# A change to a kernel

A Trainium2 kernel in raw Bass. Each change is traced through the code before it is run; then its result is given, and at the end why.

## The inputs

From the reference program:

~~~python
kernel_name = 'mk_perceiver_d1_seqx_r4_9c0083'
~~~

The reference program's inputs, by name, type and shape:

~~~text
x: float32 [2, 256, 256]
ctx_1024: float32 [2, 4096, 256]
L0_xattn_w_q: float32 [256, 1024]
L0_xattn_w_k: float32 [256, 1024]
L0_xattn_w_v: float32 [256, 1024]
L0_xattn_w_o: float32 [1024, 256]
L0_attn_Wq: float32 [256, 1024]
L0_attn_Wkv: float32 [256, 2048]
L0_attn_Wo: float32 [1024, 256]
L0_attn_pre_proj: float32 [16, 16]
L0_attn_post_proj: float32 [16, 16]
L0_attn_mem_k: float32 [16, 16, 64]
L0_attn_mem_v: float32 [16, 16, 64]
L0_ffn_w_gate: float32 [768, 256]
L0_ffn_w_up: float32 [768, 256]
L0_ffn_w_down: float32 [256, 768]
~~~

## The kernel

This version passes the check below. Parts that the changes do not touch are left out, as marked.

~~~python
from contextlib import ExitStack
import concourse.bass as bass
from concourse import mybir
F32 = mybir.dt.float32
F32R = mybir.dt.float32r
ALU = mybir.AluOpType
ACT = mybir.ActivationFunctionType
X = mybir.AxisListType.X
P = 128
BATCH, SEQ, D = 2, 256, 256
CTX = 4096
HEADS, DH = 16, 64
INNER = HEADS * DH
TOK_TILES = BATCH * SEQ // P
QT = SEQ // P
DC = D // P
PAIRS = HEADS // 2
SCALE = DH ** -0.5
EPS = 1e-5
class Resources:
    def __init__(self, nc, stack):
        self.nc, self.stack = nc, stack
    def sbuf(self, name, shape, dtype=F32):
        return self.stack.enter_context(self.nc.sbuf_tensor(name, shape, dtype))
    def psum(self, name, shape, dtype=F32):
        return self.stack.enter_context(self.nc.psum_tensor(name, shape, dtype))
    def sem(self, name):
        return self.stack.enter_context(self.nc.semaphore(name))
def wait_past(eng, sem, value):
    if not isinstance(value, int) or value > 0:
        eng.wait_ge(sem, value)
NORMALISED = 3 * TOK_TILES
# ... lines 33 to 46 left out
def invert_std(pool, moments, power, chain, inverse_std):
    pool.memset(power[:, :], -0.5).then_inc(inverse_std, 1)
    pool.wait_ge(chain, 2 * TOK_TILES)
    pool.tensor_scalar(moments[:, :, 1], moments[:, :, 1], EPS, None, ALU.add).then_inc(inverse_std, 1)
    pool.wait_ge(inverse_std, 2)
    pool.tensor_tensor(moments[:, :, 1], moments[:, :, 1], power[:, :], ALU.pow).then_inc(inverse_std, 1)
def cross_attention(nc, x, ctx_in, w_q, w_k, w_v, w_o, x_res, ident):
    CHUNK = 512
    STEPS = CTX // CHUNK
    KT = CHUNK // P
    LOAD = 4
    LOADS = CTX // P // LOAD
    HALF = CTX // P // 2
    PAIR = 2 * DH
    V_TILES = HALF // STEPS
    A, B = 0, 1
    with ExitStack() as stack:
# ... lines 64 to 99 left out
        SLOTS = 1 + len(more_rows)
# ... lines 101 to 128 left out
        max_chain = r.sem("max_chain")
        maxT_made = r.sem("maxT_made")
        max_ready = r.sem("max_ready")
        scores_made = r.sem("scores_made")
        exp_done = r.sem("exp_done")
        sum_done = r.sem("sum_done")
        fold_done = r.sem("fold_done")
        pv_done = r.sem("pv_done")
        den_made = r.sem("den_made")
        recip_done = r.sem("recip_done")
        outT_ready = r.sem("outT_ready")
        y_made = r.sem("y_made")
        y_added = r.sem("y_added")
        def v_before(b, i):
            return b * (PAIRS + 1) * STEPS + (0 if is_first(i) else (i + 1) * STEPS)
        def v_pieces(b, i, parity, j):
            for_next = not (isinstance(i, int) and i == PAIRS - 1)
            if is_first(i):
                return [(2 * j, parity, for_next), (2 * j + 1, 1 - parity, False)]
            return [(j, parity, for_next)]
        def v_bank(m):
            return (v_ps, out_ps)[m % 2]
        def slot_of(n):
            slots = [m % SLOTS if m < LOADS else 0 for m in range(n + 1)]
            return slots[n], slots[:n].count(slots[n])
        def rows_of(n):
            slot = slot_of(n)[0]
            return ctx_rows[:, :, :] if slot == 0 else more_rows[slot - 1]
        def load_before(n):
            return max(m for m in range(n) if slot_of(m)[0] == slot_of(n)[0])
        def pairs_of_batch(eng, b, body):
            body(b * PAIRS, b, 0, 0)
            with eng.Fori(0, PAIRS // 2 - 2) as k:
                for parity in (1, 0):
                    i = k * 2 + (2 - parity)
                    body(b * PAIRS + i, b, i, parity)
            for i in range(PAIRS - 3, PAIRS):
                body(b * PAIRS + i, b, i, i % 2)
        def context_banks(n):
            return [k_ps[c][:, :] if n >= LOADS else scores[n % 2][:, c, :] for c in range(DC)]
        def context_high(act, n):
            act.wait_ge(ctxT_made, n + 1)
            for c, bank in enumerate(context_banks(n)):
                act.activation(ctxT_hi[:, c, n % LOADS * CHUNK:(n % LOADS + 1) * CHUNK], bank, ACT.Copy
                               ).then_inc(ctx_high, 1)
        def context_low(dve, n):
            keys = slice(n % LOADS * CHUNK, (n % LOADS + 1) * CHUNK)
            for c, bank in enumerate(context_banks(n)):
                dve.wait_ge(ctx_high, DC * n + c + 1)
                dve.tensor_tensor(ctxT_lo[:, c, keys], bank, ctxT_hi[:, c, keys].bitcast(F32), ALU.subtract
                                  ).then_inc(ctx_low, 1)
        def next_group(b, i, j):
            last_pair = isinstance(i, int) and i == PAIRS - 1 and b < BATCH - 1
            return (b + 1) * LOADS + j - 1 if last_pair and j > 0 else None
        def is_first(it):
            return isinstance(it, int) and it == 0
        def stays_in_batch(i):
            return not (isinstance(i, int) and i == PAIRS - 1)
        def last_batch(b, i):
            return b - 1 if is_first(i) else b
        x_tiles = x.rearrange("b (t p) d -> p (b t) d", p=P)
        ctx_tiles = ctx_in.rearrange("b (p t) d -> b p t d", p=P)
        block = stack.enter_context(nc.Block())
        @block.sync
        def _(sp):
            def load_weights(i):
                widths = (PAIR, PAIR, PAIR if isinstance(i, int) and i == PAIRS - 1 else 2 * PAIR)
                for n, (w, width) in enumerate(zip((w_q, w_k, w_v), widths)):
                    sp.dma_start(w_raw[:, :, n * PAIR:n * PAIR + width],
                                 w[:, bass.ds(i * PAIR, width)].rearrange("(c p) n -> p c n", p=P)
                                 ).then_inc(w_loaded, 16)
            sp.dma_start(x_res[:, :, :], x_tiles).then_inc(x_loaded, 16)
            for b in range(BATCH):
                for n in range(b * LOADS, (b + 1) * LOADS):
                    slot, before = slot_of(n)
                    if before > 0:
                        sp.wait_ge(ctxT_made, load_before(n) + 1)
                    tiles = slice(n % LOADS * LOAD, (n % LOADS + 1) * LOAD)
                    sp.dma_start(rows_of(n), ctx_tiles[b, :, tiles, :]).then_inc(ctx_loaded[slot], 16)
                    if n == SLOTS - 1:
                        load_weights(0)
                def body(it, b, i, parity):
                    wait_past(sp, w_low, it)
                    wait_past(sp, wq_copied, it)
                    if not is_first(it):
                        load_weights(i)
                    wait_past(sp, y_made, it)
                    sp.dma_start(wo_pair[:, :], w_o[bass.ds(i * P, P), :]).then_inc(wo_loaded, 16)
                pairs_of_batch(sp, b, body)
        @block.gpsimd
        def _(pool):
            pool.memset(ident[:, :], 0.0).then_inc(ident_made, 1)
            pool.wait_ge(ident_made, 1)
            pool.affine_select(out=ident[:, :], in_=ident[:, :], compare_op=ALU.not_equal, fill=1.0, base=0,
                               pattern=[[-1, P]], channel_multiplier=1).then_inc(ident_made, 1)
            pool.memset(ones[:, :], 1.0).then_inc(consts_ready, 1)
            pool.memset(neg_max[:, :, :], 0.0).then_inc(consts_ready, 1)
            invert_std(pool, moments, power, norm_chain, inverse_std)
            pool.wait_ge(norm_chain, NORMALISED)
            pool.memset(k_ones[DH:P, A, :].bitcast(F32), 0.0).then_inc(consts_ready, 1)
            pool.wait_ge(consts_ready, 3)
            pool.memset(k_ones[0:DH, B, :].bitcast(F32), 0.0).then_inc(consts_ready, 1)
            pool.wait_ge(consts_ready, 4)
            pool.memset(k_ones[0:1, B, :].bitcast(F32), 1.0).then_inc(consts_ready, 1)
            def body(it, b, i, parity):
                pool.wait_ge(w_high, it + 1)
                pool.tensor_tensor(w_lo[:, :, :], w_raw[:, :, PAIR:], w_hi[:, :, :].bitcast(F32),
                                   ALU.subtract).then_inc(w_low, 1)
                pool.wait_ge(w_low, it + 1)
                for j in range(STEPS):
                    keys = slice(j * CHUNK, (j + 1) * CHUNK)
                    pool.wait_ge(k_staged, STEPS * it + j + 1)
                    pool.wait_ge(k_high, 2 * (STEPS * it + j) + 2)
                    staged = k_staged_rows[j % 2]
                    pool.tensor_tensor(k_split[DH:P, A, keys], staged[0:DH], k_split[0:DH, A, keys].bitcast(F32),
                                       ALU.subtract).then_inc(k_low, 1)
                    pool.tensor_tensor(k_split[0:DH, B, keys], staged[DH:P], k_split[DH:P, B, keys].bitcast(F32),
                                       ALU.subtract).then_inc(k_low, 1)
                pool.wait_ge(k_low, 2 * STEPS * (it + 1))
            pool.wait_ge(consts_ready, 5)
            for b in range(BATCH):
                pairs_of_batch(pool, b, body)
        @block.scalar
        def _(act):
            def split_weights(it, b, i):
                act.wait_ge(w_loaded, 48 * it + 48)
                wait_past(act, v_made, v_before(b, i))
                act.activation(w_hi[:, :, :], w_raw[:, :, PAIR:], ACT.Copy).then_inc(w_high, 1)
                act.activation(wq_pair[:, :, :], w_raw[:, :, 0:PAIR], ACT.Copy).then_inc(wq_copied, 1)
            def copy_v(b, i, parity, j):
                for m, half, for_next in v_pieces(b, i, parity, j):
                    act.wait_ge(v_made, v_before(b, i) + m + 1)
                    src = v_bank(m)[:, :].rearrange("p (t d) -> p t d", t=V_TILES)
                    tiles = slice(j * V_TILES, (j + 1) * V_TILES)
                    if for_next:
                        act.activation(v_far[:, parity, tiles, :], src[:, :, PAIR:2 * PAIR], ACT.Copy)
                    own = v_near[:, tiles, :] if half == parity else v_far[:, half, tiles, :]
                    act.activation(own, src[:, :, 0:PAIR], ACT.Copy).then_inc(v_copied, 1)
            def high_queries(it):
                act.wait_ge(q_made, it + 1)
                for h in (A, B):
                    for half in (0, DH):
                        act.activation(q_twice[half:half + DH, h, :], v_ps[h * DH:(h + 1) * DH, 0:SEQ],
                                       ACT.Copy).then_inc(q_high, 1)
            def high_keys(it, j):
                keys = slice(j * CHUNK, (j + 1) * CHUNK)
                act.wait_ge(k_made, STEPS * it + j + 1)
                ps = k_ps[j % 2]
                act.activation(k_split[0:DH, A, keys], ps[0:DH, :], ACT.Copy).then_inc(k_high, 1)
                act.activation(k_split[DH:P, B, keys], ps[DH:P, :], ACT.Copy).then_inc(k_high, 1)
            def stage_keys(it, j):
                if j >= 2:
                    act.wait_ge(k_low, 2 * (STEPS * it + j - 1))
                elif not is_first(it):
                    act.wait_ge(sum_done, 2 * STEPS * it - 2)
                    act.wait_ge(pv_done, STEPS * it - 1)
                act.activation(k_staged_rows[j % 2], k_ps[j % 2][:, :], ACT.Copy).then_inc(k_staged, 1)
            def body(it, b, i, parity):
                if is_first(i):
                    if b > 0:
                        split_weights(it, b, i)
                    high_queries(it)
                for j in range(STEPS + 1):
                    if j < STEPS:
                        keys = slice(j * CHUNK, (j + 1) * CHUNK)
                        if j > 0 or is_first(i):
                            high_keys(it, j)
                        stage_keys(it, j)
                    if j > 0:
                        keys = slice((j - 1) * CHUNK, j * CHUNK)
                        act.wait_ge(k_high, 2 * (STEPS * it + j))
                        act.activation(k_ones[0:DH, A, keys], k_split[0:DH, A, keys].bitcast(F32), ACT.Copy
                                       ).then_inc(k_copied, 1)
                        act.activation(k_ones[DH:P, B, keys], k_split[DH:P, B, keys].bitcast(F32), ACT.Copy
                                       ).then_inc(k_copied, 1)
                    if j > 3:
                        copy_v(b, i, parity, j - 4)
                copy_v(b, i, parity, STEPS - 3)
                copy_v(b, i, parity, STEPS - 2)
                act.wait_ge(maxT_made, it + 1)
                act.activation(q_low_max[DH:P, A, :], k_ps[0][DH:P, 0:SEQ], ACT.Copy).then_inc(max_ready, 1)
                for j in range(STEPS):
                    for h in (A, B):
                        n = 2 * (STEPS * it + j) + h
                        act.wait_ge(scores_made, n + 1)
                        if j == 0 and h == A:
                            act.wait_ge(k_low, 2 * STEPS * (it + 1))
                        if j >= 2 or not is_first(it):
                            act.wait_ge(sum_done, n - 3)
                            act.wait_ge(pv_done, STEPS * it + j - 1)
                        act.activation(probs[:, j % 2, h, :], flat_scores[h], ACT.Exp, scale=SCALE
                                       ).then_inc(exp_done, 1)
                    if j == 0:
                        copy_v(b, i, parity, STEPS - 1)
                    if j == 3 and stays_in_batch(i):
                        split_weights(it + 1, b, i + 1)
                    if next_group(b, i, j) is not None:
                        context_high(act, next_group(b, i, j))
                if stays_in_batch(i):
                    high_queries(it + 1)
                    high_keys(it + 1, 0)
                if next_group(b, i, STEPS) is not None:
                    context_high(act, next_group(b, i, STEPS))
            for b in range(BATCH):
                if b == 0:
                    for n in range(LOADS):
                        context_high(act, n)
                        if n == LOADS - 3:
                            split_weights(0, 0, 0)
                    act.wait_ge(consts_ready, 5)
                    act.activation(k_ones[DH:DH + 1, A, :], ones[DH:DH + 1, 0:1].to_broadcast([1, CTX]), ACT.Copy
                                   ).then_inc(ones_a, 1)
                pairs_of_batch(act, b, body)
        @block.vector
        def _(dve):
            dve.wait_ge(x_loaded, 16)
            normalise_rows(dve, x_res, xn, stats, moments, norm_chain, inverse_std)
            def divide(before):
                dve.wait_ge(den_made, before + 1)
                dve.reciprocal(recip, out_ps[:, 0:SEQ]).then_inc(recip_done, 1)
                dve.wait_ge(recip_done, before + 1)
                wait_past(dve, y_made, before)
                dve.tensor_tensor(outT[:, :], out_ps[:, SEQ:2 * SEQ], recip, ALU.mult).then_inc(outT_ready, 1)
            def add_output(before, b):
                dve.wait_ge(y_made, before + 1)
                dst = x_res[:, b * QT:(b + 1) * QT, :]
                dve.tensor_tensor(dst, dst, out_ps[:, :].rearrange("p (t d) -> p t d", t=QT), ALU.add
                                  ).then_inc(y_added, 1)
            def body(it, b, i, parity):
                def low_queries():
                    dve.wait_ge(q_high, 4 * it + 4)
                    dve.tensor_tensor(q_low_max[0:DH, A, :], v_ps[0:DH, 0:SEQ], q_twice[0:DH, A, :].bitcast(F32),
                                      ALU.subtract).then_inc(q_low, 1)
                    dve.tensor_tensor(q_low_max[DH:P, B, :], v_ps[DH:P, 0:SEQ], q_twice[DH:P, B, :].bitcast(F32),
                                      ALU.subtract).then_inc(q_low, 1)
                for j in range(STEPS + 1):
                    if j == 1 and not is_first(it):
                        divide(it - 1)
                    if j > 0:
                        for h in (A, B):
                            dve.wait_ge(pre_made, 2 * (STEPS * it + j - 1) + h + 1)
                            dve.tensor_reduce(step_max[:, :, 1 - h, j - 1], scores[h][:, :, :], X, ALU.max
                                              ).then_inc(max_done, 1)
                    if j == 2:
                        low_queries()
                    if j == 3 and not is_first(it):
                        add_output(it - 1, last_batch(b, i))
                dve.wait_ge(max_done, 2 * STEPS * (it + 1))
                dve.tensor_reduce(row_max[:, :, :], step_max[:, :, :, :], X, ALU.max).then_inc(max_chain, 1)
                dve.wait_ge(max_chain, 2 * it + 1)
                if is_first(it):
                    dve.wait_ge(consts_ready, 2)
                dve.tensor_scalar(neg_max[:, :, 0:P:DH], row_max[:, :, :], -1.0, None, ALU.mult
                                  ).then_inc(max_chain, 1)
                dve.wait_ge(maxT_made, it + 1)
                dve.tensor_copy(q_low_max[0:DH, B, :], k_ps[0][0:DH, 0:SEQ]).then_inc(max_ready, 1)
                for j in range(STEPS):
                    for h in (A, B):
                        n = 2 * (STEPS * it + j) + h
                        dve.wait_ge(exp_done, n + 1)
                        if j == 0:
                            dve.tensor_copy(prob_sum[:, h, :], probs[:, 0, h, :]).then_inc(sum_done, 1)
                        else:
                            dve.wait_ge(sum_done, n - 1)
                            dve.tensor_tensor(prob_sum[:, h, :], prob_sum[:, h, :], probs[:, j % 2, h, :], ALU.add
                                              ).then_inc(sum_done, 1)
                    if next_group(b, i, j) is not None:
                        context_low(dve, next_group(b, i, j))
                dve.wait_ge(sum_done, 2 * STEPS * (it + 1))
                half = KT * SEQ // 2
                dve.tensor_tensor(prob_sum[:, :, 0:half], prob_sum[:, :, 0:half], prob_sum[:, :, half:2 * half],
                                  ALU.add).then_inc(fold_done, 1)
                dve.wait_ge(fold_done, 2 * it + 1)
                dve.tensor_tensor(prob_sum[:, :, 0:SEQ], prob_sum[:, :, 0:SEQ], prob_sum[:, :, SEQ:2 * SEQ],
                                  ALU.add).then_inc(fold_done, 1)
                if next_group(b, i, STEPS) is not None:
                    context_low(dve, next_group(b, i, STEPS))
            for b in range(BATCH):
                for n in range(LOADS if b == 0 else 0):
                    context_low(dve, n)
                    if n == 3:
                        for c in range(DC):
                            dve.wait_ge(xT_made, c + 1)
                            dve.tensor_copy(xnT[:, c, :], k_ps[c][:, :]).then_inc(xT_copied, 1)
                pairs_of_batch(dve, b, body)
            divide(BATCH * PAIRS - 1)
            add_output(BATCH * PAIRS - 1, BATCH - 1)
        @block.tensor
        def _(pe):
            mm = pe.matmul
            pe.wait_ge(ident_made, 2)
            def transpose_context(n):
                slot, before = slot_of(n)
                pe.wait_ge(ctx_loaded[slot], 16 * (before + 1))
                if n >= LOADS:
                    pe.wait_ge(ctx_low, DC * n)
                elif n >= 2:
                    pe.wait_ge(ctx_low, DC * (n - 1))
                for t in range(LOAD):
                    for c in range(DC):
                        last = pe.transpose(context_banks(n)[c][:, t * P:(t + 1) * P],
                                            rows_of(n)[:, t, c * P:(c + 1) * P], ident[:, :])
                last.then_inc(ctxT_made, 1)
            def transpose_x():
                pe.wait_ge(norm_chain, NORMALISED)
                for c in range(DC):
                    for t in range(TOK_TILES):
                        last = pe.transpose(k_ps[c][:, t * P:(t + 1) * P], xn[:, t, c * P:(c + 1) * P], ident[:, :])
                    last.then_inc(xT_made, 1)
            def project_q(it, b):
                pe.wait_ge(wq_copied, it + 1)
                for c in range(DC):
                    last = mm(v_ps[:, 0:SEQ], wq_pair[:, c, :], xnT[:, c, b * SEQ:(b + 1) * SEQ],
                              start=(c == 0), stop=(c == DC - 1))
                last.then_inc(q_made, 1)
            def passes_of():
                return [(w, s, c) for w, s in ((w_hi, ctxT_lo), (w_lo, ctxT_hi), (w_hi, ctxT_hi)) for c in range(DC)]
            def project_k(it, j):
                passes = passes_of()
                for n, (w, s, c) in enumerate(passes):
                    last = mm(k_ps[j % 2][:, :], w[:, c, 0:PAIR], s[:, c, j * CHUNK:(j + 1) * CHUNK],
                              start=(n == 0), stop=(n == len(passes) - 1))
                last.then_inc(k_made, 1)
            def project_v(it, b, i, parity, j, tiles=None):
                passes = passes_of()
                pieces = v_pieces(b, i, parity, j)
                todo = [(piece, t) for piece in pieces for t in range(V_TILES)]
                if tiles is not None:
                    todo = todo[len(todo) // 2:] if tiles else todo[:len(todo) // 2]
                for (m, half, for_next), t in todo:
                    if t == 0 and m == 0:
                        pe.wait_ge(q_low, 2 * it + 2)
                    elif t == 0 and m == 1:
                        wait_past(pe, y_added, it)
                    elif t == 0:
                        pe.wait_ge(v_copied, v_before(b, i) + m - 1)
                    width = 2 * PAIR if for_next else PAIR
                    tile = half * HALF + j * V_TILES + t
                    for n, (w, s, c) in enumerate(passes):
                        last = mm(v_bank(m)[:, t * 2 * PAIR:t * 2 * PAIR + width], s[:, c, tile * P:(tile + 1) * P],
                                  w[:, c, PAIR:PAIR + width], start=(n == 0), stop=(n == len(passes) - 1))
                    if t == V_TILES - 1:
                        last.then_inc(v_made, 1)
            def scores_for_max(it, j):
                keys = slice(j * CHUNK, (j + 1) * CHUNK)
                for h in (A, B):
                    pe.wait_ge(k_low, 2 * (STEPS * it + j) + h + 1)
                    if j > 0:
                        pe.wait_ge(max_done, 2 * (STEPS * it + j - 1) + h + 1)
                    else:
                        wait_past(pe, exp_done, 2 * STEPS * it)
                    for qt in range(QT):
                        last = mm(scores[h][:, qt, :], q_twice[:, h, qt * P:(qt + 1) * P], k_split[:, h, keys],
                                  start=True, stop=True)
                    last.then_inc(pre_made, 1)
            def scores_by_keys(it, j, h):
                if j > 0:
                    pe.wait_ge(exp_done, 2 * (STEPS * it + j - 1) + h + 1)
                for t in range(KT):
                    keys = slice((j * KT + t) * P, (j * KT + t + 1) * P)
                    out = flat_scores[h][:, t * SEQ:(t + 1) * SEQ]
                    mm(out, k_split[:, h, keys], q_twice[:, h, :], start=True, stop=False)
                    last = mm(out, k_ones[:, h, keys], q_low_max[:, h, :], start=False, stop=True)
                last.then_inc(scores_made, 1)
            def product_with_v(it, b, i, parity, j):
                if j == 0:
                    pe.wait_ge(v_copied, v_before(b, i) + len(v_pieces(b, i, parity, 0)) * STEPS)
                pe.wait_ge(exp_done, 2 * (STEPS * it + j) + 2)
                for t in range(KT):
                    half, tile = (j * KT + t) // HALF, (j * KT + t) % HALF
                    v = v_near[:, tile, :] if half == parity else v_far[:, 1 - parity, tile, :]
                    for h in (A, B):
                        last = mm(out_ps[h * DH:(h + 1) * DH, SEQ:2 * SEQ], v[:, h * DH:(h + 1) * DH],
                                  probs[:, j % 2, h, t * SEQ:(t + 1) * SEQ],
                                  start=(j == 0 and t == 0), stop=(j == STEPS - 1 and t == KT - 1))
                last.then_inc(pv_done, 1)
            def sum_over_keys(it):
                pe.wait_ge(fold_done, 2 * it + 2)
                for h in (A, B):
                    last = mm(out_ps[h * DH:(h + 1) * DH, 0:SEQ], ones[:, :], prob_sum[:, h, 0:SEQ],
                              start=True, stop=True)
                last.then_inc(den_made, 1)
            def project_output(it):
                pe.wait_ge(outT_ready, it + 1)
                pe.wait_ge(wo_loaded, 16 * (it + 1))
                for qt in range(QT):
                    last = mm(out_ps[:, qt * D:(qt + 1) * D], outT[:, qt * P:(qt + 1) * P], wo_pair[:, :],
                              start=True, stop=True)
                last.then_inc(y_made, 1)
            def body(it, b, i, parity):
                if is_first(i):
                    project_q(it, b)
                for j in range(STEPS):
                    if j >= 2:
                        pe.wait_ge(k_staged, STEPS * it + j - 1)
                    if is_first(i):
                        pe.wait_ge(w_low, it + 1)
                        pe.wait_ge(ctx_low, DC * (j + 1 if b == 0 else (b + 1) * LOADS))
                    if j > 0 or is_first(i):
                        project_k(it, j)
                    if j == (0 if is_first(i) else 1) and not is_first(it):
                        sum_over_keys(it - 1)
                    if j == 2 and is_first(i):
                        pe.wait_ge(ctx_low, DC * (b + 1) * LOADS)
                    if j > 1:
                        if j == 2:
                            pe.wait_ge(q_high, 4 * it + 4)
                        scores_for_max(it, j - 2)
                    if j == 3 and not is_first(it):
                        project_output(it - 1)
                    if j > 3:
                        project_v(it, b, i, parity, j - 4)
                scores_for_max(it, STEPS - 2)
                project_v(it, b, i, parity, STEPS - 4)
                scores_for_max(it, STEPS - 1)
                project_v(it, b, i, parity, STEPS - 3)
                project_v(it, b, i, parity, STEPS - 2)
                if is_first(it):
                    pe.wait_ge(consts_ready, 5)
                    pe.wait_ge(ones_a, 1)
                pe.wait_ge(max_chain, 2 * it + 2)
                for qt in range(QT):
                    last = pe.transpose(k_ps[0][:, qt * P:(qt + 1) * P], neg_max[:, qt, :], ident[:, :])
                last.then_inc(maxT_made, 1)
                project_v(it, b, i, parity, STEPS - 1, tiles=0)
                pe.wait_ge(q_low, 2 * it + 2)
                pe.wait_ge(max_ready, 2 * it + 2)
                pe.wait_ge(k_copied, 2 * STEPS * (it + 1))
                for j in range(STEPS):
                    for h in (A, B):
                        scores_by_keys(it, j, h)
                    if j == 0:
                        project_v(it, b, i, parity, STEPS - 1, tiles=1)
                    if j > 0:
                        product_with_v(it, b, i, parity, j - 1)
                    if next_group(b, i, j) is not None:
                        transpose_context(next_group(b, i, j))
                if stays_in_batch(i):
                    project_q(it + 1, b)
                    pe.wait_ge(w_low, it + 2)
                    project_k(it + 1, 0)
                product_with_v(it, b, i, parity, STEPS - 1)
                if next_group(b, i, STEPS) is not None:
                    transpose_context(next_group(b, i, STEPS))
            for b in range(BATCH):
                for n in range(LOADS if b == 0 else 0):
                    transpose_context(n)
                    if n == 2:
                        transpose_x()
                if b == 0:
                    pe.wait_ge(xT_copied, DC)
                pairs_of_batch(pe, b, body)
            sum_over_keys(BATCH * PAIRS - 1)
            project_output(BATCH * PAIRS - 1)
MEM = 16
KEYS = MEM + SEQ
ROWS = P // HEADS
GPS = 2
STEP_ROWS = GPS * ROWS
SA_STEPS = SEQ // STEP_ROWS
RING = 3
LOW = -3.0e38
PADDED = MEM + SEQ
SECOND = P // STEP_ROWS - 1
TAIL = KEYS - 2 * P
TAIL_ROWS = 32
FF = 768
FC = FF // P
BLOCK = 32
NB = FF * D // P // BLOCK
W_MAX = 2.0 ** 3 - 1.0
ROUND = 1.5 * 2.0 ** 23
TINY = 1e-12
WT_BANKS = FF * D // P // 512
GATE, UP, DOWN = range(3)
W_OPS = 9
W_PARTS = 6
def load_ffn_weight(sp, dst, w, loaded):
    sp.dma_start(dst.rearrange("p (t i) -> p t i", t=w.shape[0] // P),
                 w.rearrange("(t p) i -> p t i", p=P)).then_inc(loaded, 16)
def quantise_weight(dve, part, w, scales, chain, done):
    blocks = [P, NB, BLOCK]
    w = w.rearrange("p (b k) -> p b k", k=BLOCK)
    top, bottom, scale, inverse = (scales[:, n, :] for n in range(4))
    if part == 0:
        dve.tensor_reduce(top, w, X, ALU.max).then_inc(chain, 1)
    elif part == 1:
        dve.tensor_reduce(bottom, w, X, ALU.min).then_inc(chain, 1)
    elif part == 2:
        dve.wait_ge(chain, done + 2)
        dve.scalar_tensor_tensor(top, bottom, -1.0, top, ALU.mult, ALU.max).then_inc(chain, 1)
        dve.wait_ge(chain, done + 3)
        dve.tensor_scalar(scale, top, 1.0 / W_MAX, TINY, ALU.mult, ALU.max).then_inc(chain, 1)
        dve.wait_ge(chain, done + 4)
        dve.reciprocal(inverse, scale).then_inc(chain, 1)
    elif part == 3:
        dve.wait_ge(chain, done + 5)
        dve.tensor_tensor(w, w, inverse.unsqueeze(2).to_broadcast(blocks), ALU.mult).then_inc(chain, 1)
    elif part == 4:
        dve.wait_ge(chain, done + 6)
        dve.tensor_scalar(w, w, ROUND, ROUND, ALU.add, ALU.subtract).then_inc(chain, 1)
        dve.wait_ge(chain, done + 7)
        dve.tensor_scalar(w, w, W_MAX, -W_MAX - 1.0, ALU.min, ALU.max).then_inc(chain, 1)
    else:
        dve.wait_ge(chain, done + 8)
        dve.tensor_tensor(w, w, scale.unsqueeze(2).to_broadcast(blocks), ALU.mult).then_inc(chain, 1)
def transpose_weight(pe, w, row_tiles, k, out, ident):
    width = FF * D // P // row_tiles
    c, t = k // row_tiles, k % row_tiles
    return pe.transpose(out, w[:, t * width + c * P:t * width + (c + 1) * P], ident[:, :])
def self_attention(nc, w_q, w_kv, w_o, pre_proj, post_proj, mem_k, mem_v, w_gate, w_up, w_down, ffn_wT,
                   x_res, ident):
    with ExitStack() as stack:
        r = Resources(nc, stack)
        LATE = SEQ - SECOND * STEP_ROWS
        shared = r.sbuf("shared", [P, HEADS * (SEQ + LATE)])
        wq_sb = shared[:, 0:DC * INNER].rearrange("p (c n) -> p c n", c=DC)
        wkv_sb = shared[:, DC * INNER:3 * DC * INNER].rearrange("p (c n) -> p c n", c=DC)
        mixed = [shared[:, 0:HEADS * SEQ].rearrange("p (k i) -> p k i", k=HEADS),
                 shared[:, HEADS * SEQ:].rearrange("p (k i) -> p k i", k=HEADS)]
        wide = r.sbuf("wide", [P, 3 * FF * D // P])
        hidden_w = [wide[:, n * FF * D // P:(n + 1) * FF * D // P] for n in (GATE, UP, DOWN)]
        mixed_tail = r.sbuf("mixed_tail", [BATCH * TAIL_ROWS, HEADS, STEP_ROWS])
        w_scales = r.sbuf("w_scales", [P, 4, NB])
        wo_sb = r.sbuf("wo_sb", [P, PAIRS, D])
        normed = r.sbuf("normed", [P, PAIRS * SEQ])
        xn = normed[:, 0:TOK_TILES * D].rearrange("p (t d) -> p t d", t=TOK_TILES)
        xnT = r.sbuf("xnT2", [P, DC, BATCH * PADDED + TAIL_ROWS - TAIL])
        xnT_tokens = xnT[:, :, 0:BATCH * PADDED].rearrange("p c (b n) -> p c b n", b=BATCH)[:, :, :, MEM:PADDED]
        outT = normed[:, :].rearrange("p (k i) -> p k i", k=PAIRS)
        stats = r.sbuf("stats2", [P, TOK_TILES, 6])
        moments = r.sbuf("moments2", [P, TOK_TILES, 2])
        power = r.sbuf("power2", [P, TOK_TILES])
        q_sb = r.sbuf("q_sb", [P, PAIRS, BATCH * SEQ])
        kT = r.sbuf("kT", [P, PAIRS, BATCH, KEYS])
        v_sb = r.sbuf("v_sb", [P, TOK_TILES, INNER])
        v_tail = r.sbuf("v_tail", [BATCH * TAIL_ROWS, INNER])
        memk_sb = r.sbuf("memk_sb", [P, 2, DH])
        dots_sb = r.sbuf("dots_sb", [P, HEADS, KEYS])
        grouped = r.sbuf("grouped", [P, 2, P // ROWS, KEYS])
        expd = r.sbuf("expd", [P, RING, GPS, KEYS])
        proj_sb = r.sbuf("proj_sb", [HEADS, 2, HEADS])
        spread = r.sbuf("spread", [HEADS, P])
        same_row = r.sbuf("same_row", [P, ROWS])
        rep = r.sbuf("rep", [P, 2, HEADS])
        kron = r.sbuf("kron", [P, 2, HEADS, ROWS])
        kron_scaled = r.sbuf("kron_scaled", [P, RING, GPS, P])
        row_of = r.sbuf("row_of", [P, 1])
        columns = r.sbuf("columns", [P, GPS, STEP_ROWS])
        weighted = r.sbuf("weighted", [P, ROWS])
        causal = r.sbuf("causal", [P, GPS, STEP_ROWS])
        top = r.sbuf("top", [P, RING, GPS])
        neg_top = r.sbuf("neg_top", [P, RING, GPS])
        total = r.sbuf("total", [P, RING, GPS])
        inv_total = r.sbuf("inv_total", [P, RING, GPS])
        bank = [r.psum(f"bank{n}", [P, 2, 512]) for n in range(4)]
        wq_in = r.sem("wq_in")
        wkv_in = r.sem("wkv_in")
        wo_in = r.sem("wo_in")
        hidden_in = r.sem("hidden_in")
        hidden_chain = r.sem("hidden_chain")
        hidden_made = r.sem("hidden_made2")
        hidden_copied = r.sem("hidden_copied2")
        small_in = r.sem("small_in")
        norm_chain = r.sem("norm_chain2")
        inverse_std = r.sem("inverse_std2")
        xT_made = r.sem("xT_made2")
        xT_copied = r.sem("xT_copied2")
        consts = r.sem("consts")
        padded = r.sem("padded")
        memv_in = r.sem("memv_in")
        kron_made = r.sem("kron_made")
        kron_chain = r.sem("kron_chain")
        memk_made = r.sem("memk_made")
        memk_copied = r.sem("memk_copied")
        proj_made = r.sem("proj_made")
        proj_copied = [r.sem("proj_by_act"), r.sem("proj_by_dve")]
        dots_made = r.sem("dots_made")
        dots_copied = [r.sem("dots_by_act"), r.sem("dots_by_dve")]
        regrouped = [[r.sem(f"regrouped_{eng}{pair}") for pair in range(PAIRS)] for eng in ("sp", "pool")]
        mix_made = r.sem("mix_made")
        masked = r.sem("masked")
        top_done = r.sem("top_done")
        neg_done = r.sem("neg_done")
        exp_done = r.sem("exp_done2")
        tail_zero = r.sem("tail_zero")
        inv_done = r.sem("inv_done")
        kron_done = r.sem("kron_done")
        post_made = r.sem("post_made")
        mixed_by_act = r.sem("mixed_by_act")
        mixed_by_dve = r.sem("mixed_by_dve")
# ... lines 720 to 723 left out
        Q, K, V = range(3)
        projections = [(kind, n) for n in range(PAIRS) for kind in (Q, K)] + [(V, n) for n in range(2 * TOK_TILES + 2)]
        NPROJ = len(projections)
        NQK = 2 * PAIRS
        def mix_places(n, at, end):
            ring = [bank[2][:, 0, :], bank[2][:, 1, :], bank[3][:, 0, :]][n % RING]
            if end <= 512 // GPS:
                return [ring.rearrange("p (g c) -> p g c", g=GPS)[:, :, at:end]]
            return [ring[:, at:end].unsqueeze(1), bank[3][:, 1, at:end].unsqueeze(1)]
        def mix_group(n, g, keys):
            places = mix_places(n, 0, keys)
            return places[0][:, g, :] if len(places) == 1 else places[g][:, 0, :]
        def places_until(n):
            return n + n // SA_STEPS
        def projection_bank(n):
            return bank[2 + n % 4 // 2][:, n % 2, :]
        def hidden_bank(n):
            return bank[2 + n // 2 % 2][:, n % 2, :]
        def down_bank(n):
            return bank[n % WT_BANKS // 2][:, n % WT_BANKS % 2, :]
        def dot_keys(t):
            return MEM + (t + 1) * P
        def step_keys(s):
            return MEM + (s + 1) * STEP_ROWS
        def regroup(eng, b, t, half):
            if b > 0:
                eng.wait_ge(mix_made, (b - 1) * SA_STEPS + (t + 1) * SA_STEPS // QT)
            for h in range(half, HEADS, 2):
                n = (b * QT + t) * PAIRS + h // 2
                eng.wait_ge(dots_copied[n % 2], n // 2 + 1)
                keys = dot_keys(t)
                eng.dma_start(grouped[h * ROWS:(h + 1) * ROWS, t, :, 0:keys], dots_sb[:, h, 0:keys]
                              ).then_inc(regrouped[h % 2][h // 2], 16)
# ... lines 757 to 817 left out
        def copy_dots(eng, scaled_copy, n):
            t = n // PAIRS % QT
            pair = n % PAIRS
            keys = dot_keys(t)
            eng.wait_ge(dots_made, n + 1)
            if n >= PAIRS:
                for half in range(2):
                    eng.wait_ge(regrouped[half][pair], 16 * (n // PAIRS))
            scaled_copy(dots_sb[:, 2 * pair:2 * pair + 2, 0:keys], bank[n % 2][:, :, 0:keys]
                        ).then_inc(dots_copied[n % 2], 1)
        def mixed_place(n, to, skipped=0):
            i = n % SA_STEPS * STEP_ROWS - skipped
            return to[:, :, i:i + STEP_ROWS].rearrange("p k (g r) -> p g k r", g=GPS)
        def late_steps(n):
            return n // SA_STEPS * (SA_STEPS - SECOND) + max(0, n % SA_STEPS - SECOND)
        def mixed_source(n, rows, half, at):
            return bank[n % 2][0:rows, half, at:at + GPS * P].rearrange("p (g k r) -> p g k r", g=GPS, k=HEADS)
        @block.scalar
        def _(act):
            def copy(out, src):
                return act.activation(out, src, ACT.Copy)
            def scaled_copy(out, src):
                return act.activation(out, src, ACT.Copy, scale=SCALE)
            def copy_projections(first, end):
                for n in range(first, end, 2):
                    act.wait_ge(proj_made, n + 1)
                    copy_projection(copy, n)
            def exponentials(n):
                keys = step_keys(n % SA_STEPS)
                act.wait_ge(neg_done, n + 1)
                if n >= RING:
                    act.wait_ge(post_made, n - RING + 1)
                    act.wait_ge(inv_done, n - RING + 1)
                for g in range(GPS):
                    act.activation(expd[:, n % RING, g, 0:keys], mix_group(n, g, keys), ACT.Exp,
                                   bias=neg_top[:, n % RING, g:g + 1], accum_out=total[:, n % RING, g:g + 1]
                                   ).then_inc(exp_done, 1)
            def copy_mixed(n):
                act.wait_ge(post_made, n + 1)
                copy(mixed_place(n, mixed[0]), mixed_source(n, P, 0, 0)).then_inc(mixed_by_act, 1)
            def copy_scores(b, t):
                for n in range((b * QT + t) * PAIRS, (b * QT + t + 1) * PAIRS, 2):
                    copy_dots(act, scaled_copy, n)
            for m in range(PAIRS):
                copy_projections(2 * m, 2 * m + 2)
                if m > 0 and (m - 1) % 2 == 0:
                    copy_dots(act, scaled_copy, m - 1)
            if (PAIRS - 1) % 2 == 0:
# ... lines 866 to 871 left out
            def copy_weight(n, src):
                act.wait_ge(hidden_made, n + 1)
                copy(ffn_wT[:, n // WT_BANKS, n % WT_BANKS * 512:(n % WT_BANKS + 1) * 512], src
                     ).then_inc(hidden_copied, 1)
# ... lines 876 to 896 left out
        def _(dve):
# ... lines 898 to 926 left out
            def copy_projections(first, end):
                for n in range(first + 1, end, 2):
                    dve.wait_ge(proj_made, n + 1)
                    copy_projection(dve.tensor_copy, n)
                    m, part = n // 2 // W_PARTS, n // 2 % W_PARTS
                    if m > UP:
                        continue
                    if m > 0 and part == 0:
                        dve.wait_ge(hidden_chain, m * W_OPS)
                    quantise_weight(dve, part, hidden_w[m], w_scales, hidden_chain, m * W_OPS)
            def scaled_copy(out, src):
                return dve.tensor_scalar(out, src, SCALE, None, ALU.mult)
# ... lines 939 to 952 left out
            def invert(n):
                dve.wait_ge(exp_done, GPS * (n + 1))
                dve.reciprocal(inv_total[:, n % RING, :], total[:, n % RING, :]).then_inc(inv_done, 1)
                dve.wait_ge(inv_done, n + 1)
                if n >= RING:
                    dve.wait_ge(post_made, n - RING + 1)
                for g in range(GPS):
                    dve.tensor_scalar(kron_scaled[:, n % RING, g, :], kron[:, 1, :, :], inv_total[:, n % RING, g:g + 1],
                                      None, ALU.mult).then_inc(kron_done, 1)
            def copy_mixed(n):
                if n % SA_STEPS < SECOND:
                    return
                dve.wait_ge(post_made, n + 1)
                if n % SA_STEPS == SA_STEPS - 1:
                    rows = slice(n // SA_STEPS * TAIL_ROWS, n // SA_STEPS * TAIL_ROWS + TAIL)
                    dve.tensor_copy(mixed_tail[rows, :, :].rearrange("p k (g r) -> p g k r", g=GPS),
                                    mixed_source(n, TAIL, 1, GPS * P))
                ins = dve.tensor_copy(mixed_place(n, mixed[1], SECOND * STEP_ROWS), mixed_source(n, P, 1, 0))
                ins.then_inc(mixed_by_dve, 1)
            def copy_scores(b, t):
                for n in range((b * QT + t) * PAIRS + 1, (b * QT + t + 1) * PAIRS, 2):
                    copy_dots(dve, scaled_copy, n)
            for m in range(PAIRS):
                copy_projections(2 * m, 2 * m + 2)
                if m > 0 and (m - 1) % 2 == 1:
                    copy_dots(dve, scaled_copy, m - 1)
            if (PAIRS - 1) % 2 == 1:
# ... lines 980 to 1009 left out
        def _(pe):
# ... lines 1011 to 1018 left out
            def small_constants():
                pe.wait_ge(small_in, 16 * (2 + PAIRS))
                pe.wait_ge(consts, 3 + GPS * STEP_ROWS)
                mm(bank[1][:, 0, 0:2 * HEADS], spread[:, :], proj_sb[:, :, :].rearrange("p a k -> p (a k)"),
                   start=True, stop=True).then_inc(kron_made, 1)
                pe.transpose(bank[1][:, 1, 0:P], memk_sb[:, :, :].rearrange("p a d -> p (a d)"), ident[:, :]
                             ).then_inc(memk_made, 1)
            def project(n):
# ... lines 1027 to 1034 left out
                for c in range(DC):
# ... lines 1036 to 1039 left out
                    else:
# ... lines 1041 to 1045 left out
                        else:
                            w = [xnT[:, c, b * PADDED + QT * P:b * PADDED + QT * P + TAIL_ROWS] for b in range(BATCH)]
                    if kind == V and m >= 2 * TOK_TILES:
                        for b in range(BATCH):
                            last = mm(projection_bank(n)[b * TAIL_ROWS:(b + 1) * TAIL_ROWS], w[b], a,
# ... lines 1051 to 1054 left out
            def dots(n):
                t, b, pair = n // PAIRS % QT, n // PAIRS // QT, n % PAIRS
                keys = dot_keys(t)
                if n >= 2:
                    pe.wait_ge(dots_copied[n % 2], (n - 2) // 2 + 1)
                for half in range(2):
                    tokens = (b * QT + t) * P
                    rows = slice(half * DH, (half + 1) * DH)
                    last = mm(bank[n % 2][:, half, 0:keys], q_sb[rows, pair, tokens:tokens + P],
                              kT[rows, pair, b, 0:keys], start=True, stop=True)
                last.then_inc(dots_made, 1)
# ... lines 1066 to 1110 left out
            def output(n):
                for pair in range(PAIRS):
                    last = mm(bank[2 + n % 2][:, 1, 0:D], outT[:, pair, n % QT * P:(n % QT + 1) * P], wo_sb[:, pair, :],
                              start=(pair == 0), stop=(pair == PAIRS - 1))
                last.then_inc(y_made, 1)
            def all_dots(b, t):
                for n in range((b * QT + t) * PAIRS, (b * QT + t + 1) * PAIRS):
                    dots(n)
            def dots_of_pair(m):
                for eng in range(2):
                    pe.wait_ge(proj_copied[eng], m + 1)
                dots(m)
# ... lines 1123 to 1135 left out
            for m in (GATE, UP):
                pe.wait_ge(hidden_chain, (m + 1) * W_OPS)
                for k in range(4 * WT_BANKS):
                    at = m * WT_BANKS + k // 4
                    if k % 4 == 0 and at >= 4:
                        pe.wait_ge(hidden_copied, at - 3)
                    last = transpose_weight(pe, hidden_w[m], FC, k, hidden_bank(at)[:, k % 4 * P:(k % 4 + 1) * P], ident)
# ... lines 1143 to 1146 left out
            for b in range(BATCH):
# ... lines 1148 to 1158 left out
                for n in range(first, first + SA_STEPS + RING - 1):
                    if n < first + SA_STEPS:
                        mix(n)
                    if n == first + RING - 1 and b > 0:
                        pe.wait_ge(hidden_copied, 3 * WT_BANKS)
                    if n >= first + RING - 1:
# ... lines 1165 to 1177 left out
def gated_ffn(nc, ffn_wT, x_res, out, ident):
    A_MAX = 2.0 ** 15 - 1.0
    U_STEPS = 65536.0
    N = BATCH * SEQ
    TOP, BOTH, SCL, INV, PRE = FC, FC + 1, FC + 2, FC + 3, FC + 4
    with ExitStack() as stack:
# ... lines 1184 to 1226 left out
        INPUT, GATES, UPS, GATED, PRODUCT = range(5)
        CHUNKS = [1, FC, FC, FC, FC]
        BEFORE = [sum(CHUNKS[:n]) for n in range(6)]
        SCALES = [2, 2, 2, 3, 3]
        SCALED = [sum(SCALES[:n + 1]) for n in range(5)]
        thirds = [slice(k * FC // 3, (k + 1) * FC // 3) for k in range(3)]
        tokens = [slice(t * P, (t + 1) * P) for t in range(TOK_TILES)]
        def hidden_bank(n):
            return bank[n % 6]
        def scale_of(which):
            return limits[:, which, SCL:SCL + 1]
        def inverse_of(which):
            return limits[:, which, INV:INV + 1]
        block = stack.enter_context(nc.Block())
        @block.sync
        def _(sp):
            for t in range(TOK_TILES):
                sp.wait_ge(y_added, t + 1)
                sp.dma_start(out.rearrange("b (t p) d -> p (b t) d", p=P)[:, t, :], x_res[:, t, :]).then_inc(stored, 16)
            sp.wait_ge(stored, 16 * TOK_TILES)
        @block.gpsimd
        def _(pool):
            invert_std(pool, moments, power, norm_chain, inverse_std)
            pool.memset(moves[:, 0:1], ROUND).then_inc(moves_set, 1)
            pool.memset(moves[:, 1:2], -ROUND).then_inc(moves_set, 1)
            for n in range(5):
                pool.wait_ge(top_found, n + 1)
                pool.partition_all_reduce(limits[:, n, BOTH:BOTH + 1], limits[:, n, TOP:TOP + 1], P,
                                          bass.bass_isa.ReduceOp.max).then_inc(peak, 1)
        @block.scalar
        def _(act):
            def move(which, t, src):
                return act.activation(t, src, ACT.Identity, bias=moves[:, 0:1], scale=inverse_of(which))
            def copy_hidden(n, place):
                act.wait_ge(hidden_made, n + 1)
                act.activation(place, hidden_bank(n)[:, :], ACT.Copy).then_inc(hidden_copied, 1)
# ... lines 1263 to 1294 left out
            def move(which, t, src):
                return dve.tensor_scalar(t, src, inverse_of(which), ROUND, ALU.mult, ALU.add)
            def hold(t):
                return dve.tensor_scalar(t, t, ROUND + A_MAX, ROUND - A_MAX - 1.0, ALU.min, ALU.max)
            def back(which, t):
                return dve.tensor_scalar(t, t, ROUND, scale_of(which), ALU.subtract, ALU.mult)
            def largest(which, c, src):
                dve.tensor_reduce(limits[:, which, c:c + 1], src, X, ALU.max, apply_absolute_value=True
                                  ).then_inc(peak_read, 1)
            def find_top(which):
                a = limits[:, which, :]
                dve.wait_ge(peak_read, BEFORE[which + 1])
                dve.tensor_reduce(a[:, TOP:TOP + 1], a[:, 0:CHUNKS[which]], X, ALU.max).then_inc(top_found, 1)
            def find_scale(which, unit=1.0, pre=None):
                a = limits[:, which, :]
                done = SCALED[which] - SCALES[which]
                dve.wait_ge(peak, which + 1)
                dve.tensor_scalar(a[:, SCL:SCL + 1], a[:, BOTH:BOTH + 1], 1.0 / A_MAX if pre is None else pre,
                                  TINY * unit, ALU.mult, ALU.max).then_inc(scaled, 1)
                dve.wait_ge(scaled, done + 1)
                dve.reciprocal(a[:, INV:INV + 1], a[:, SCL:SCL + 1]).then_inc(scaled, 1)
                dve.wait_ge(scaled, done + 2)
# ... lines 1317 to 1441 left out
def perceiver_layer(nc, x, ctx_1024, x_w_q, x_w_k, x_w_v, x_w_o, a_w_q, a_w_kv, a_w_o, pre_proj, post_proj,
                    mem_k, mem_v, w_gate, w_up, w_down, out):
    with ExitStack() as stack:
        r = Resources(nc, stack)
        ident = r.sbuf("ident", [P, P])
        x_res = r.sbuf("x_res", [P, TOK_TILES, D])
        cross_attention(nc, x, ctx_1024, x_w_q, x_w_k, x_w_v, x_w_o, x_res, ident)
        ffn_wT = r.sbuf("ffn_wT", [P, 3, FF * D // P])
        self_attention(nc, a_w_q, a_w_kv, a_w_o, pre_proj, post_proj, mem_k, mem_v, w_gate, w_up, w_down, ffn_wT,
                       x_res, ident)
        gated_ffn(nc, ffn_wT, x_res, out, ident)
_INS = ['x', 'ctx_1024', 'L0_xattn_w_q', 'L0_xattn_w_k', 'L0_xattn_w_v', 'L0_xattn_w_o', 'L0_attn_Wq',
        'L0_attn_Wkv', 'L0_attn_Wo', 'L0_attn_pre_proj', 'L0_attn_post_proj', 'L0_attn_mem_k', 'L0_attn_mem_v',
        'L0_ffn_w_gate', 'L0_ffn_w_up', 'L0_ffn_w_down']
_OUTS = [((2, 256, 256), 'float32')]
def kernel(**inputs):
# ... lines 1458 to 1463 left out
    for name in _INS:
        a = _np.ascontiguousarray(inputs[name])
        arrays[f"in_{name}_dram"] = a
        args.append(nc.dram_tensor(f"in_{name}_dram", a.shape, _mybir.dt.from_np(a.dtype), kind="ExternalInput").ap())
    for i, (shape, dtype) in enumerate(_OUTS):
        dt = _mybir.dt.from_np(_np.dtype(dtype))
        args.append(nc.dram_tensor(f"out_{i}_dram", shape, dt, kind="ExternalOutput").ap())
# ... lines 1471 to 1475 left out
~~~

## The check

Each version is built for the chip and then run in the instruction-level simulator with its race detector on. The run must end, and the outputs must be finite and agree with the reference within bounds. A version can fail by a data race, a semaphore race, a deadlock, NaN or inf, wrong values, a read of memory that it has not written, or a refusal by the build. The simulator fills memory that was never written with NaN and refuses most reads of bytes that still belong to an earlier tile.

## Change 1, to the kernel above

~~~diff
--- before.py
+++ after.py
@@ -301,9 +301,8 @@
                                        ).then_inc(k_copied, 1)
                         act.activation(k_ones[DH:P, B, keys], k_split[DH:P, B, keys].bitcast(F32), ACT.Copy
                                        ).then_inc(k_copied, 1)
-                    if j > 3:
-                        copy_v(b, i, parity, j - 4)
-                copy_v(b, i, parity, STEPS - 3)
+                    if j > 2:
+                        copy_v(b, i, parity, j - 3)
                 copy_v(b, i, parity, STEPS - 2)
                 act.wait_ge(maxT_made, it + 1)
                 act.activation(q_low_max[DH:P, A, :], k_ps[0][DH:P, 0:SEQ], ACT.Copy).then_inc(max_ready, 1)
@@ -536,12 +535,11 @@
                         scores_for_max(it, j - 2)
                     if j == 3 and not is_first(it):
                         project_output(it - 1)
-                    if j > 3:
-                        project_v(it, b, i, parity, j - 4)
+                    if j > 2:
+                        project_v(it, b, i, parity, j - 3)
                 scores_for_max(it, STEPS - 2)
-                project_v(it, b, i, parity, STEPS - 4)
+                project_v(it, b, i, parity, STEPS - 3)
                 scores_for_max(it, STEPS - 1)
-                project_v(it, b, i, parity, STEPS - 3)
                 project_v(it, b, i, parity, STEPS - 2)
                 if is_first(it):
                     pe.wait_ge(consts_ready, 5)
~~~

### Trace

1. Hunk 1 (ACT `body`): `copy_v` for step j-4, run when j > 3, becomes step j-3, run when j > 2, and the separate `copy_v(..., STEPS - 3)` goes. It touches v_ps and out_ps reads, v_near and v_far writes, and the semaphores v_made and v_copied.
Hunk 2 (PE `body`): `project_v` for step j-4 becomes step j-3 from j=3 on. The call after `scores_for_max(it, STEPS - 2)` becomes STEPS-3, and the later STEPS-3 call goes. It touches v_ps and out_ps writes, and the waits on q_low, y_added and v_copied.

2. Coverage with STEPS = 8. PE: j=3..7 gives v steps 0..4, then 5 and 6, then 7 in two halves. ACT: its loop runs j=3..8 and gives 0..5, then 6, then 7 inside the exp loop. Each step is still produced and copied once and in order, so `v_before(b, i) + m + 1` keeps its meaning.

3. Does ACT's earlier copy starve PE or Pool? In the first trip, ACT at j=3 has done high_keys, stage_keys(3) and the k_ones copies before it waits on v_made. PE at j=3 needs `k_staged` 2, `project_k(it, 3)`, `scores_for_max(it, 1)` and then v step 0. Those scores need k_low from steps 0 and 1, which Pool makes from k_staged and k_high already issued. At it=0 that does not block. At j=4, PE needs k_staged 3, which precedes ACT's copy as well.

4. Can m=0 overwrite v_ps while queries are still read? `pe.wait_ge(q_low, 2 * it + 2)` comes first. DVE runs `low_queries()` at its j=2, after the reductions of score step 1. PE issues `scores_for_max(it, 1)` at j=3, before project_v. q_low in turn follows q_high, so both readers are finished. This wait orders the access and can be met.

5. Could early v copies hit v_near or v_far while the preceding pair's product reads them? ACT waits for v_made from a matmul issued after `product_with_v(..., STEPS - 1)` of that pair. The Trainium skill's TensorE page says matmuls start and complete in program order, so that v_made implies the products are done.

6. Now m=1, which writes out_ps and has `wait_past(pe, y_added, it)`. For a pair with i > 0, `v_pieces` returns a single piece (j, ...), so m=1 belongs to v step 1, now at PE j=4. Before it PE has issued `scores_for_max(it, 2)`. DVE can then finish its j=3 reductions and run `add_output(it - 1, ...)`. The wait is met in a middle trip such as it=3: y_added reaches 3.

7. For i=0, `v_pieces` returns m = 2j and 2j+1, so v step 0 contains both m=0 and m=1. At it=0 `wait_past` skips the value 0, and the first pair goes through.

8. The other i=0 pair is b=1: `body(b * PAIRS, b, 0, 0)` gives it=8. PE at j=3 issues scores_for_max(8, 1), then `project_output(7)`, then project_v step 0. Its m=1 waits for y_added >= 8. Which increments exist? Only `add_output` makes them, once for each it-1 from 0 upward; bodies 1..7 gave 7. The eighth is add_output(7) in DVE's body 8.

9. What stands before that on DVE? The condition is `if j == 3 and not is_first(it)`, placed after the reductions of j=3. Those wait for `pre_made, 2 * (STEPS * it + j - 1) + h + 1` = 2*(64+2)+1 = 133 for h=A. After scores_for_max(8, 1), pre_made is 2*66 = 132. The 133rd increment comes from scores_for_max(8, 2), which PE issues at j=4, behind the blocked project_v.

10. Is there a way out? PE's waits and matmuls are in one stream; the page on TensorE allows only weight loads to move ahead, not later matmuls past a wait. DVE's queue is strict FIFO, so add_output cannot pass the reduction. `y_made` from project_output(7) does arrive, since divide(7) ran at DVE j=1, yet it cannot help a DVE held on pre_made. Before the change, step 0 was at j=4, after scores_for_max(8, 2), so the cycle was absent.

11. Remaining check: ACT in body 8 at j=3 waits on v_made for m=0 and then m=1. The second never comes, so ACT stops as well. The left-out lines in the first stage are declarations and helpers; the printed uses show every y_added increment in the cross-attention.

12. The shifted work leaves the memory orderings examined intact through it=7. At it=8, PE waits for y_added 8 while DVE waits for pre_made 133, each held by the other, on every schedule. The forecast is a hang at the start of the second batch, before any output is stored.

Verdict before the run: it deadlocks (chance of passing: 2 in 100).

### Result

The version deadlocked.

~~~text
DeadlockException: Deadlock detected!
simulate(): machine quiescent with 53 timeline(s) still parked — deadlock:
  core 0 I-13815: parked on SemWait { wait: SyncWait { sync_type: semaphore, id: 144, ant_name: Some("y_made"), wait_mode: sem_ge_reg, wait_value: None, wait_reg: Some("SP_tmp_162") }, receive_overhead_ns: 0 }
  core 0 I-2260: parked on SemWait { wait: SyncWait { sync_type: semaphore, id: 129, ant_name: Some("v_made"), wait_mode: sem_ge_imm, wait_value: Some(74), wait_reg: None }, receive_overhead_ns: 8 }
  core 0 I-4386: parked on SemWait { wait: SyncWait { sync_type: semaphore, id: 131, ant_name: Some("pre_made"), wait_mode: sem_ge_imm, wait_value: Some(133), wait_reg: None }, receive_overhead_ns: 7 }
[cut]
~~~

## Trying a fix

Steps 8 to 10 found this. DVE parks on pre_made 133; ACT parks on v_made 74, which is 72 + m + 1 for m=1 at b=1, i=0. A repair must issue add_output(7) before the reductions that need scores_for_max(8, 2), keeping project_v early.

~~~diff
--- before.py
+++ after.py
@@ -371,5 +371,5 @@
                     if j == 2:
                         low_queries()
-                    if j == 3 and not is_first(it):
+                    if j == 2 and not is_first(it):
                         add_output(it - 1, last_batch(b, i))
                 dve.wait_ge(max_done, 2 * STEPS * (it + 1))
~~~

At j == 2, add_output follows low_queries and needs y_made from project_output(it - 1). PE reaches that after scores_for_max(it, 1), with max_done for step 0 and outT_ready already supplied at DVE j=1, so no new cycle appears. Every y_added count and the out_ps ordering stay. The remaining risk is a race hidden by the deadlock in the earlier V copies of the second batch; the v_made and v_copied waits appear to cover them. Chance of passing: 93 in 100.

The patched version passed the check.

The patched version passed, not run on a chip; the pass confirms that `add_output(7)` can run before step 2's reductions and that no hidden race was reported. The patch cures the wait cycle and keeps all earlier V steps. It gives up reducing step 2 before the addition. "A repair must issue add_output(7) before the reductions" is too strong: PE could instead issue the m=1 piece of each batch's first pair after `scores_for_max(it, 2)`, which would give up the earlier place of that one piece. That alternative was not run.

## Why change 1 failed

The deciding rule comes from the code: a wait must not need an increment that sits behind it, directly or through another engine. The passing kernel was protected because v step 0 followed `scores_for_max(it, 2)`, so the reductions ahead of the addition could finish first. The skill pages give strict FIFO for VectorE and let TensorE pull only LDWEIGHTS ahead, so a chip would hang too; not run.

The trace in hindsight. The forecast was right, by the real cause. Steps 8 and 9 decided it, and recounted, both hold. Step 11's claim that ACT stops at m=1 is borne out by the message. Step 11 rests partly on unseen text when it calls the left-out lines "declarations and helpers"; the parked waits agree with its conclusion about y_added. PE's own parked line is not in the printed part of the message, so its wait for y_added 8 is read from the code. The patched version, which keeps the earlier v steps, also settles the doubts of steps 3 to 6 for the simulator: Pool is not starved, and no race is reported on v_ps, v_near or v_far. The trace named no second fault, and the run of the patched version showed none.

To carry over. When work is moved earlier in a pipelined loop, take each wait it carries and check that the engine that answers it needs, before that answer, nothing that the moved work now precedes. Do this separately for the first iteration of a later batch, where one step here holds two pieces.
